# State-scan phase: a deeper buffer ring for the C rows copied out of PSUM, with its views and waits

A Trainium2 kernel in raw Bass, reviewed for correctness before it was run.

## The reference

~~~python
import numpy as np
import jax
import jax.numpy as jnp
def _softmax(x, axis=-1):
    return jax.nn.softmax(x, axis=axis)
def _gelu(x):
    return jax.nn.gelu(x, approximate=True)
def _silu(x):
    return jax.nn.silu(x)
def _sigmoid(x):
    return jax.nn.sigmoid(x)
def _layernorm(x, axis=-1, eps=1e-05):
    m = jnp.mean(x, axis=axis, keepdims=True)
    v = jnp.var(x, axis=axis, keepdims=True)
    return (x - m) / jnp.sqrt(v + eps)
def _scatter_add(tgt, idx, src, axis=0):
    return tgt.at[idx].add(src)
def _segment_sum(src, seg, n):
    return jax.ops.segment_sum(src, seg, n)
kernel_name = 'mk_recurrent_d1_jaxref_r8_fcbeb9'
def setup_inputs(seed: int=0):
    np.random.seed(seed)
    _w = jnp.asarray
    def _L0_attn_setup():
        import jax, jax.numpy as jnp
        import numpy as np
        import math
        D_MODEL = 128
        D_INNER = 256
        D_HALF = D_INNER // 2
        D_STATE = 16
        D_CONV = 4
        DT_RANK = 64
        B_SZ = 4
        L = 256
        def _dw_conv(x, w, b):
            y = jax.lax.conv_general_dilated(x, w, window_strides=(1,), padding='SAME', feature_group_count=x.shape[-1], dimension_numbers=('NWC', 'WIO', 'NWC'))
            return y + b
        def _selective_scan(u, delta, A, Bc, Cc, D):
            b, l, d = u.shape
            n = A.shape[1]
            def step(h, inp):
                d_t, u_t, B_t, C_t = inp
                dA = jnp.exp(d_t[..., None] * A)
                h = dA * h + (d_t * u_t)[..., None] * B_t[:, None, :]
                y = jnp.einsum('bdn,bn->bd', h, C_t)
                return (h, y)
            h0 = jnp.zeros((b, d, n), u.dtype)
            xs = (jnp.moveaxis(delta, 1, 0), jnp.moveaxis(u, 1, 0), jnp.moveaxis(Bc, 1, 0), jnp.moveaxis(Cc, 1, 0))
            _, ys = jax.lax.scan(step, h0, xs)
            return jnp.moveaxis(ys, 0, 1) + u * D
        key = jax.random.key(seed)
        ks = jax.random.split(key, 12)
        x = jax.random.normal(ks[0], (B_SZ, L, D_MODEL), jnp.float32)
        W_in = jax.random.normal(ks[1], (D_MODEL, D_INNER), jnp.float32) * D_MODEL ** (-0.5)
        conv_x_w = jax.random.normal(ks[2], (D_CONV, 1, D_HALF), jnp.float32) * D_CONV ** (-0.5)
        conv_x_b = jnp.zeros((D_HALF,), jnp.float32)
        conv_z_w = jax.random.normal(ks[3], (D_CONV, 1, D_HALF), jnp.float32) * D_CONV ** (-0.5)
        conv_z_b = jnp.zeros((D_HALF,), jnp.float32)
        W_xdbl = jax.random.normal(ks[4], (D_HALF, DT_RANK + 2 * D_STATE), jnp.float32) * D_HALF ** (-0.5)
        dt_init_std = DT_RANK ** (-0.5)
        W_dt = jax.random.uniform(ks[5], (DT_RANK, D_HALF), jnp.float32, -dt_init_std, dt_init_std)
        rand_vals = jax.random.uniform(ks[6], (D_HALF,))
        dt_bias = jnp.exp(rand_vals * (math.log(0.1) - math.log(0.001)) + math.log(0.001))
        dt_bias = jnp.clip(dt_bias, 0.0001)
        inv_dt = dt_bias + jnp.log(-jnp.expm1(-dt_bias))
        D = jnp.ones((D_HALF,), jnp.float32)
        W_out = jax.random.normal(ks[7], (D_INNER, D_MODEL), jnp.float32) * D_INNER ** (-0.5)
        b_out = jnp.zeros((D_MODEL,), jnp.float32)
        return dict(x=x, W_in=W_in, conv_x_w=conv_x_w, conv_x_b=conv_x_b, conv_z_w=conv_z_w, conv_z_b=conv_z_b, W_xdbl=W_xdbl, W_dt=W_dt, inv_dt=inv_dt, D=D, W_out=W_out, b_out=b_out)
    _L0_attn_in = _L0_attn_setup()
    def _L0_ffn_setup():
        import jax, jax.numpy as jnp
        import numpy as np
        DIM = 128
        DEPTH = 6
        HEADS = 16
        DIM_HEAD = 64
        WINDOW = 32
        INNER = HEADS * DIM_HEAD
        DIM_INNER = int(DIM * 4 * 2 / 3)
        QK_SCALE = 8.0
        def shift_tokens(t):
            a, s = jnp.split(t, 2, -1)
            s = jnp.pad(s, ((0, 0), (1, 0), (0, 0)))[:, :-1]
            return jnp.concatenate([a, s], -1)
        def l2norm(t):
            return t / jnp.maximum(jnp.linalg.norm(t, axis=-1, keepdims=True), 1e-12)
        def rotate_half(x):
            x1, x2 = jnp.split(x, 2, -1)
            return jnp.concatenate([-x2, x1], -1)
        def rotary_tables(n):
            half = jnp.arange(0, DIM_HEAD, 2, dtype=jnp.float32)
            inv_freq = 1.0 / 10000.0 ** (half / DIM_HEAD)
            t = jnp.arange(n, dtype=jnp.float32)
            freqs = t[:, None] * inv_freq[None, :]
            freqs = jnp.concatenate([freqs, freqs], -1)
            base_scale = (half + 0.4 * DIM_HEAD) / (1.4 * DIM_HEAD)
            power = (t - n // 2) / (WINDOW // 2)
            scale = base_scale[None, :] ** power[:, None]
            scale = jnp.concatenate([scale, scale], -1)
            return (freqs, scale)
        def local_attention(q, k, v):
            b, h, n, d = q.shape
            w = WINDOW
            nw = n // w
            bq = q.reshape(b, h, nw, w, d)
            bk = k.reshape(b, h, nw, w, d)
            bv = v.reshape(b, h, nw, w, d)
            def look(t):
                p = jnp.pad(t, ((0, 0), (0, 0), (1, 0), (0, 0), (0, 0)))
                return jnp.concatenate([p[:, :, :nw], p[:, :, 1:]], axis=3)
            bk2, bv2 = (look(bk), look(bv))
            seq = jnp.arange(n).reshape(nw, w)
            seq_p = jnp.pad(seq, ((1, 0), (0, 0)), constant_values=-1)
            jt = jnp.concatenate([seq_p[:nw], seq_p[1:]], axis=1)
            it = seq[:, :, None]
            jb = jt[:, None, :]
            mask = (it < jb) | (it > jb + w) | (jb == -1)
            sim = jnp.einsum('bhwie,bhwje->bhwij', bq, bk2) * QK_SCALE
            sim = jnp.where(mask, -jnp.finfo(sim.dtype).max, sim)
            attn = jax.nn.softmax(sim, -1)
            out = jnp.einsum('bhwij,bhwje->bhwie', attn, bv2)
            return out.reshape(b, h, n, d)
        def attn_layer(x, Wqkv, qs, ksc, Wo):
            b, n, _ = x.shape
            qkv = x @ Wqkv
            q, k, v = jnp.split(qkv, 3, -1)
            sh = lambda t: t.reshape(b, n, HEADS, DIM_HEAD).transpose(0, 2, 1, 3)
            q, k, v = (sh(q), sh(k), sh(v))
            q = l2norm(q) * qs
            k = l2norm(k) * ksc
            freqs, scale = rotary_tables(n)
            cos, sin = (jnp.cos(freqs), jnp.sin(freqs))
            q = q * cos * scale + rotate_half(q) * sin * scale
            inv = 1.0 / scale
            k = k * cos * inv + rotate_half(k) * sin * inv
            out = local_attention(q, k, v)
            out = out.transpose(0, 2, 1, 3).reshape(b, n, INNER)
            return out @ Wo
        def ffn_layer(x, g, bln, W1, b1, W2, b2):
            mu = x.mean(-1, keepdims=True)
            var = ((x - mu) ** 2).mean(-1, keepdims=True)
            xn = (x - mu) / jnp.sqrt(var + 1e-05) * g + bln
            hg = xn @ W1 + b1
            a, gate = jnp.split(hg, 2, -1)
            return a * jax.nn.gelu(gate, approximate=False) @ W2 + b2
        key = jax.random.key(seed)
        ks = jax.random.split(key, 8)
        B, N = (2, 256)
        init = lambda k, shape: jax.random.normal(k, shape, jnp.float32) * 0.02
        return {'x': jax.random.normal(ks[0], (B, N, DIM), jnp.float32), 'Wqkv': init(ks[1], (DEPTH, DIM, 3 * INNER)), 'q_scale': jnp.ones((DEPTH, DIM_HEAD), jnp.float32), 'k_scale': jnp.ones((DEPTH, DIM_HEAD), jnp.float32), 'Wo': init(ks[2], (DEPTH, INNER, DIM)), 'ln_g': jnp.ones((DEPTH, DIM), jnp.float32), 'ln_b': jnp.zeros((DEPTH, DIM), jnp.float32), 'W1': init(ks[3], (DEPTH, DIM, 2 * DIM_INNER)), 'b1': jnp.zeros((DEPTH, 2 * DIM_INNER), jnp.float32), 'W2': init(ks[4], (DEPTH, DIM_INNER, DIM)), 'b2': jnp.zeros((DEPTH, DIM), jnp.float32)}
    _L0_ffn_in = _L0_ffn_setup()
    _d = {'L0_attn_x': _L0_attn_in['x'], 'L0_attn_W_in': _L0_attn_in['W_in'], 'L0_attn_conv_x_w': _L0_attn_in['conv_x_w'], 'L0_attn_conv_x_b': _L0_attn_in['conv_x_b'], 'L0_attn_conv_z_w': _L0_attn_in['conv_z_w'], 'L0_attn_conv_z_b': _L0_attn_in['conv_z_b'], 'L0_attn_W_xdbl': _L0_attn_in['W_xdbl'], 'L0_attn_W_dt': _L0_attn_in['W_dt'], 'L0_attn_inv_dt': _L0_attn_in['inv_dt'], 'L0_attn_D': _L0_attn_in['D'], 'L0_attn_W_out': _L0_attn_in['W_out'], 'L0_attn_b_out': _L0_attn_in['b_out'], 'L0_ffn_Wqkv': _L0_ffn_in['Wqkv'], 'L0_ffn_q_scale': _L0_ffn_in['q_scale'], 'L0_ffn_k_scale': _L0_ffn_in['k_scale'], 'L0_ffn_Wo': _L0_ffn_in['Wo'], 'L0_ffn_ln_g': _L0_ffn_in['ln_g'], 'L0_ffn_ln_b': _L0_ffn_in['ln_b'], 'L0_ffn_W1': _L0_ffn_in['W1'], 'L0_ffn_b1': _L0_ffn_in['b1'], 'L0_ffn_W2': _L0_ffn_in['W2'], 'L0_ffn_b2': _L0_ffn_in['b2']}
    _x0 = _d['L0_attn_x']
    _d['L0_attn_x'] = jax.random.normal(jax.random.fold_in(jax.random.key(seed), 1), (16, 256, 128), dtype=_x0.dtype)
    del _x0
    return _d
def reference(L0_attn_x, L0_attn_W_in, L0_attn_conv_x_w, L0_attn_conv_x_b, L0_attn_conv_z_w, L0_attn_conv_z_b, L0_attn_W_xdbl, L0_attn_W_dt, L0_attn_inv_dt, L0_attn_D, L0_attn_W_out, L0_attn_b_out, L0_ffn_Wqkv, L0_ffn_q_scale, L0_ffn_k_scale, L0_ffn_Wo, L0_ffn_ln_g, L0_ffn_ln_b, L0_ffn_W1, L0_ffn_b1, L0_ffn_W2, L0_ffn_b2):
    def _L0_attn_ref(x, W_in, conv_x_w, conv_x_b, conv_z_w, conv_z_b, W_xdbl, W_dt, inv_dt, D, W_out, b_out):
        import jax, jax.numpy as jnp
        import numpy as np
        import math
        D_MODEL = 128
        D_INNER = 256
        D_HALF = D_INNER // 2
        D_STATE = 16
        D_CONV = 4
        DT_RANK = 64
        B_SZ = 4
        L = 256
        def _dw_conv(x, w, b):
            y = jax.lax.conv_general_dilated(x, w, window_strides=(1,), padding='SAME', feature_group_count=x.shape[-1], dimension_numbers=('NWC', 'WIO', 'NWC'))
            return y + b
        def _selective_scan(u, delta, A, Bc, Cc, D):
            b, l, d = u.shape
            n = A.shape[1]
            def step(h, inp):
                d_t, u_t, B_t, C_t = inp
                dA = jnp.exp(d_t[..., None] * A)
                h = dA * h + (d_t * u_t)[..., None] * B_t[:, None, :]
                y = jnp.einsum('bdn,bn->bd', h, C_t)
                return (h, y)
            h0 = jnp.zeros((b, d, n), u.dtype)
            xs = (jnp.moveaxis(delta, 1, 0), jnp.moveaxis(u, 1, 0), jnp.moveaxis(Bc, 1, 0), jnp.moveaxis(Cc, 1, 0))
            _, ys = jax.lax.scan(step, h0, xs)
            return jnp.moveaxis(ys, 0, 1) + u * D
        xz = x @ W_in
        xs, z = jnp.split(xz, 2, axis=-1)
        A = -jnp.tile(jnp.arange(1, D_STATE + 1, dtype=jnp.float32), (D_HALF, 1))
        xs = jax.nn.silu(_dw_conv(xs, conv_x_w, conv_x_b))
        z = jax.nn.silu(_dw_conv(z, conv_z_w, conv_z_b))
        x_dbl = xs @ W_xdbl
        dt_low, Bc, Cc = jnp.split(x_dbl, [DT_RANK, DT_RANK + D_STATE], axis=-1)
        dt = dt_low @ W_dt + inv_dt
        delta = jax.nn.softplus(dt + inv_dt)
        y = _selective_scan(xs, delta, A, Bc, Cc, D)
        y = jnp.concatenate([y, z], axis=-1)
        return y @ W_out + b_out
    def _L0_ffn_ref(x, Wqkv, q_scale, k_scale, Wo, ln_g, ln_b, W1, b1, W2, b2):
        import jax, jax.numpy as jnp
        import numpy as np
        DIM = 128
        DEPTH = 6
        HEADS = 16
        DIM_HEAD = 64
        WINDOW = 32
        INNER = HEADS * DIM_HEAD
        DIM_INNER = int(DIM * 4 * 2 / 3)
        QK_SCALE = 8.0
        def shift_tokens(t):
            a, s = jnp.split(t, 2, -1)
            s = jnp.pad(s, ((0, 0), (1, 0), (0, 0)))[:, :-1]
            return jnp.concatenate([a, s], -1)
        def l2norm(t):
            return t / jnp.maximum(jnp.linalg.norm(t, axis=-1, keepdims=True), 1e-12)
        def rotate_half(x):
            x1, x2 = jnp.split(x, 2, -1)
            return jnp.concatenate([-x2, x1], -1)
        def rotary_tables(n):
            half = jnp.arange(0, DIM_HEAD, 2, dtype=jnp.float32)
            inv_freq = 1.0 / 10000.0 ** (half / DIM_HEAD)
            t = jnp.arange(n, dtype=jnp.float32)
            freqs = t[:, None] * inv_freq[None, :]
            freqs = jnp.concatenate([freqs, freqs], -1)
            base_scale = (half + 0.4 * DIM_HEAD) / (1.4 * DIM_HEAD)
            power = (t - n // 2) / (WINDOW // 2)
            scale = base_scale[None, :] ** power[:, None]
            scale = jnp.concatenate([scale, scale], -1)
            return (freqs, scale)
        def local_attention(q, k, v):
            b, h, n, d = q.shape
            w = WINDOW
            nw = n // w
            bq = q.reshape(b, h, nw, w, d)
            bk = k.reshape(b, h, nw, w, d)
            bv = v.reshape(b, h, nw, w, d)
            def look(t):
                p = jnp.pad(t, ((0, 0), (0, 0), (1, 0), (0, 0), (0, 0)))
                return jnp.concatenate([p[:, :, :nw], p[:, :, 1:]], axis=3)
            bk2, bv2 = (look(bk), look(bv))
            seq = jnp.arange(n).reshape(nw, w)
            seq_p = jnp.pad(seq, ((1, 0), (0, 0)), constant_values=-1)
            jt = jnp.concatenate([seq_p[:nw], seq_p[1:]], axis=1)
            it = seq[:, :, None]
            jb = jt[:, None, :]
            mask = (it < jb) | (it > jb + w) | (jb == -1)
            sim = jnp.einsum('bhwie,bhwje->bhwij', bq, bk2) * QK_SCALE
            sim = jnp.where(mask, -jnp.finfo(sim.dtype).max, sim)
            attn = jax.nn.softmax(sim, -1)
            out = jnp.einsum('bhwij,bhwje->bhwie', attn, bv2)
            return out.reshape(b, h, n, d)
        def attn_layer(x, Wqkv, qs, ksc, Wo):
            b, n, _ = x.shape
            qkv = x @ Wqkv
            q, k, v = jnp.split(qkv, 3, -1)
            sh = lambda t: t.reshape(b, n, HEADS, DIM_HEAD).transpose(0, 2, 1, 3)
            q, k, v = (sh(q), sh(k), sh(v))
            q = l2norm(q) * qs
            k = l2norm(k) * ksc
            freqs, scale = rotary_tables(n)
            cos, sin = (jnp.cos(freqs), jnp.sin(freqs))
            q = q * cos * scale + rotate_half(q) * sin * scale
            inv = 1.0 / scale
            k = k * cos * inv + rotate_half(k) * sin * inv
            out = local_attention(q, k, v)
            out = out.transpose(0, 2, 1, 3).reshape(b, n, INNER)
            return out @ Wo
        def ffn_layer(x, g, bln, W1, b1, W2, b2):
            mu = x.mean(-1, keepdims=True)
            var = ((x - mu) ** 2).mean(-1, keepdims=True)
            xn = (x - mu) / jnp.sqrt(var + 1e-05) * g + bln
            hg = xn @ W1 + b1
            a, gate = jnp.split(hg, 2, -1)
            return a * jax.nn.gelu(gate, approximate=False) @ W2 + b2
        for i in range(DEPTH):
            x = attn_layer(shift_tokens(x), Wqkv[i], q_scale[i], k_scale[i], Wo[i]) + x
            x = ffn_layer(shift_tokens(x), ln_g[i], ln_b[i], W1[i], b1[i], W2[i], b2[i]) + x
        return x
    x = L0_attn_x
    xn = _layernorm(x, axis=-1)
    s = _L0_attn_ref(xn, L0_attn_W_in, L0_attn_conv_x_w, L0_attn_conv_x_b, L0_attn_conv_z_w, L0_attn_conv_z_b, L0_attn_W_xdbl, L0_attn_W_dt, L0_attn_inv_dt, L0_attn_D, L0_attn_W_out, L0_attn_b_out)
    g = _silu(_L0_ffn_ref(xn, L0_ffn_Wqkv, L0_ffn_q_scale, L0_ffn_k_scale, L0_ffn_Wo, L0_ffn_ln_g, L0_ffn_ln_b, L0_ffn_W1, L0_ffn_b1, L0_ffn_W2, L0_ffn_b2))
    x = x + s * g
    return x
_drawn_inputs = setup_inputs
def setup_inputs(seed=0):
    import zlib
    import numpy as np
    out = dict(_drawn_inputs(seed))
    spreads = {'L0_attn_conv_x_b': (0.0, 0.325),
     'L0_attn_conv_z_b': (0.0, 2.0),
     'L0_attn_D': (1.0, 0.6),
     'L0_attn_b_out': (0.0, 2.0),
     'L0_ffn_q_scale': (1.0, 0.6),
     'L0_ffn_k_scale': (1.0, 0.6),
     'L0_ffn_ln_g': (1.0, 0.6),
     'L0_ffn_ln_b': (0.0, 0.8),
     'L0_ffn_b1': (0.0, 0.8),
     'L0_ffn_b2': (0.0, 0.1)}
    factors = {'L0_attn_W_xdbl': 5.262,
     'L0_attn_W_dt': 8.0,
     'L0_attn_inv_dt': 7.51,
     'L0_ffn_W1': 5.052,
     'L0_ffn_W2': 4.97,
     'L0_attn_conv_z_w': 8.0}
    for name, (base, spread) in spreads.items():
        noise = np.random.default_rng([zlib.crc32(name.encode()), seed]).standard_normal(out[name].shape)
        drawn = base * np.exp(spread * noise) if base else spread * noise
        out[name] = jnp.asarray(drawn.astype(out[name].dtype))
    for name, factor in factors.items():
        out[name] = (out[name] * factor).astype(out[name].dtype)
    return out
~~~

## The kernel before

This version passed the check below.

Parts that the change does not touch are left out, as marked.

~~~python
from contextlib import ExitStack
import numpy as np
import concourse.bass as bass
from concourse import mybir
ALU = mybir.AluOpType
ACT = mybir.ActivationFunctionType
AX_X = mybir.AxisListType.X
F32 = mybir.dt.float32
F32R = mybir.dt.float32r
P = 128
BATCH, SEQ, DIM = 16, 256, 128
TOKENS = BATCH * SEQ
GB = 2
GT = GB * SEQ
GROUPS = TOKENS // GT
TILES = TOKENS // P
DEPTH, HEADS, DH, WINDOW = 6, 16, 64, 32
INNER = HEADS * DH
PAIRS = HEADS // 2
FF = int(DIM * 4 * 2 / 3)
FCH = [(0, 128), (128, 128), (256, FF - 256)]
D_STATE, DT_RANK, D_CONV = 16, 64, 4
QK_SCALE = 8.0
MASKED = -1e30
R_LOG2 = 24
NBLK = 2 * PAIRS
STEPS = PAIRS * GB
UW = 2 * P + WINDOW
V_QS, V_KS, V_G, V_B, V_B2, V_B1A, V_B1G, NVEC = 0, 1, 2, 3, 4, 5, 8, 11
M_CXW, M_CZW, M_CXB, M_CZB, M_DT2, M_D, M_BO, NMV = 0, 4, 8, 9, 10, 11, 12, 13
CREDIT = 1
NH = 4
VW = INNER // 4
QUADS = PAIRS // 2
KSLOT = 2
NSQ = 8
KUP = float(2 ** (R_LOG2 // 2))
ITEMS = DEPTH * GROUPS
CHUNKS = 8
WC = 512
W1C = FF
ROLES = ("prev2", "prev", "cur", "next")
BANK_STEPS = [[("prev2", "dn", 0, 4), ("next", "qk", 0, 5)],
              [("next", "qk", 1, 5)],
              [("prev", "wo", 0, 6), ("next", "qk", 2, 5)],
              [("next", "qk", 3, 5)],
              [("cur", "rqT", 1, 4), ("next", "qk", 4, 5)],
              [("next", "qk", 5, 5)],
              [("next", "qk", 6, 4)],
              [("prev", "cen", 0, 6), ("next", "qk", 7, 5)],
              [("next", "qk", 8, 4), ("prev", "var", 0, 6)],
              [("next", "qk", 9, 5)],
              [("next", "qk", 10, 4)],
              [("next", "rqT", 0, 6), ("next", "qk", 11, 5)],
              [("prev", "g", 0, 4), ("next", "qk", 12, 5)],
              [("prev", "g", 1, 6), ("prev", "g", 2, 4), ("next", "qk", 13, 5)],
              [("prev", "a", 0, 6), ("prev", "a", 1, 4), ("next", "qk", 14, 5)],
              [("next", "qk", 15, 5), ("prev", "a", 2, 6)]]
WO_STEP, NWO = 2, 4
V_STEPS = {1: ("cur", 4), 3: ("cur", 5), 5: ("cur", 6), 7: ("cur", 7),
           9: ("next", 0), 11: ("next", 1), 13: ("next", 2), 15: ("next", 3)}
QUAD_STEPS = {1: ("cur", 3), 5: ("next", 0), 8: ("next", 1), 13: ("next", 2)}
SPREAD_STEPS = {0: ("cur", 3), 4: ("cur", 4), 5: ("cur", 5), 7: ("cur", 6), 9: ("cur", 7),
                11: ("next", 0), 12: ("next", 1), 14: ("next", 2)}
SCALE_STEPS = {13: [("next", 0)], 15: [("next", 1)], 1: [("cur", 2)], 3: [("cur", 3)], 6: [("cur", 4)],
               8: [("cur", 5)], 10: [("cur", 6)], 12: [("cur", 7)]}
SCORE_TILES = [(0, 0, 0), (1, 32, 32), (2, P, P - WINDOW), (3, P + 64, P + 32)]
HALVES = np.arange(DH).reshape(2, DH // 2).T.reshape(-1)
BANK_USES = [use for step in BANK_STEPS for use in step]
BANK_OF = {use[1:3]: use[3] for use in BANK_USES}
def build(nc, x_in, W_in, W_xdbl, W_dt, W_out, mvec, Wqkv, Wo, W1, W2, lvec, tabs_c, mask_c, ident_c,
          headsum_c, statepick_c, out):
    ctx = ExitStack()
    with ctx:
        def sb(name, shape, dt=F32):
            return ctx.enter_context(nc.sbuf_tensor(name, shape, dt))
        def sem(name):
            return ctx.enter_context(nc.semaphore(name))
        xT = sb("xT", [P, TOKENS])
        rot = sb("rot", [P, 2 * PAIRS, GT])
        wide = sb("wide", [P, PAIRS, GT])
        sq = sb("sq", [P, NSQ, GT])
        vtok = sb("vtok", [P, 4, INNER])
        wqk_h = sb("wqk_h", [P, NBLK, P], F32R)
        wqk_l = sb("wqk_l", [P, NBLK, P], F32R)
        wv_h = sb("wv_h", [P, INNER], F32R)
        wv_l = sb("wv_l", [P, INNER], F32R)
        w1_h = sb("w1_h", [P, 2 * FF], F32R)
        w1_l = sb("w1_l", [P, 2 * FF], F32R)
        w2 = sb("w2", [P, 3, P])
        raw = sb("raw", [P, 2, WC])
        wo = sb("wo", [P, PAIRS, P])
        xh = sb("xh", [P, 2, GB, SEQ], F32R)
        xl = sb("xl", [P, 2, GB, SEQ], F32R)
        ab = sb("ab", [P, 2, 2, GT])
        swp = sb("swp", [P, 2, GT])
        sm = sb("sm", [P, 2, 2, UW])
        pr = sb("pr", [P, 4, 2, UW])
        pt = sb("pt", [P, 4, 2, 2, P + WINDOW])
        rkb = sb("rkb", [P, KSLOT, GT])
        rkb_r = rkb[:, :, :].bitcast(F32R)
        xn_h = sb("xn_h", [P, GT], F32R)
        xn_l = sb("xn_l", [P, GT], F32R)
        gg = sb("gg", [P, 3, GT])
        xs, xn = gg[:, 0, :], gg[:, 1, :]
        tab = sb("tab", [P, 4, SEQ])
        ltab = sb("ltab", [P, 4, SEQ])
        mask = sb("mask", [P, UW])
        ident = sb("ident", [P, P])
        headsum = sb("headsum", [P, 2, 32])
# ... lines 111 to 122 left out
        mv = sb("mv", [P, NMV])
        st = rsum[:, 0:4 * TILES].rearrange("p (a t) -> p a t", t=TILES)
        eps = sb("eps", [P, 1])
        bank = [ctx.enter_context(nc.psum_tensor(f"bank{i}", [P, GT], F32)) for i in range(8)]
        k_dram = nc.dram_tensor("k_scratch", (2, 2, 4, GT), F32, kind="Internal").ap()
        s_dram = nc.dram_tensor("s_scratch", (P, TOKENS), F32, kind="Internal").ap()
        rotw = rot[:, :, :].rearrange("p a n -> p (a n)")
        wide_f = wide[:, :, :].rearrange("p a n -> p (a n)")
        vt_f = vtok[:, :, :].rearrange("p a n -> p (a n)")
        mx = bank[1][:, UW:UW + 4].rearrange("p (t i) -> p t i", t=2)
        xtok = rotw[:, 0:TOKENS].rearrange("p (t c) -> p t c", c=DIM)
        xsq = rotw[:, TOKENS:2 * TOKENS].rearrange("p (t c) -> p t c", c=DIM)
        statepick = vt_f[:, 0:32 * P].rearrange("p (n c) -> p n c", c=P)
        pick_B, pick_C = wqk_h, wqk_l
        xd_h = (rkb_r[0:96, 0, :], xn_h[0:96, :])
        xd_l = (rkb_r[0:96, 1, :], xn_l[0:96, :])
        w_in = ab[:, 0, 0, 0:2 * P]
        w_xdbl = ab[:, 0, 1, 0:DT_RANK + 2 * D_STATE]
        w_dt = ab[:, 1, 0, 0:P]
        w_out = ab[:, 1, 1, 0:2 * P]
        PADW = SEQ + D_CONV - 1
        pad_x = sm[:, 0, :, 0:PADW]
        pad_z = sm[:, 1, :, 0:PADW]
        ct = [rot[:, i, :] for i in range(4)]
        u, z_act, delta, du = ([rot[:, i, :], rot[:, i + 1, :]] for i in (4, 6, 9, 11))
        xd, yy = rot[:, 8, :], rot[:, 13, :]
        sp = [rot[:, 14 + i, :] for i in range(2)]
        hst = [wide[:, i, :] for i in range(NH)]
        hC = [wide[:, NH + i, :] for i in range(4)]
        s_out = gg[:, 2, :]
        dA = [sq[:, i, :] for i in range(4)]
        dBu = [sq[:, 4 + i, :] for i in range(4)]
        B_sb = [pr[:, i, :, 0:SEQ] for i in range(2)]
        C_sb = [gg[:, i, :] for i in range(2)]
        consts_in = sem("consts_in")
        xtok_in = sem("xtok_in")
        link = {e: sem(f"{e}_link") for e in ("dve", "act")}
        ln0_mean = sem("ln0_mean")
        ln0_sq = sem("ln0_sq")
        ln0_var = sem("ln0_var")
        ln0_rstd = sem("ln0_rstd")
        ln0_xn = sem("ln0_xn")
        ln0_tr = sem("ln0_tr")
        ln0_xT = sem("ln0_xT")
        consts_made = sem("consts_made")
        m_proj, m_pad, m_conv, m_silu, m_xdbl, m_xd = (sem(f"m_{n}") for n in ("proj", "pad", "conv", "silu", "xdbl", "xd"))
        m_dt, m_soft, m_soft2, m_softl, m_delta, m_B, m_C = (
            sem(f"m_{n}") for n in ("dt", "soft", "soft2", "softl", "delta", "B", "C"))
        m_Bs, m_Cs, m_dA, m_dBu, m_scan, m_hC, m_acc, m_y, m_s, m_sout, m_sdma = (
            sem(f"m_{n}") for n in ("Bs", "Cs", "dA", "dBu", "scan", "hC", "acc", "y", "s", "sout", "sdma"))
        m_cv, m_rl, m_du = (sem(f"m_{n}") for n in ("cv", "rl", "du"))
        m_xh, m_xsplit = sem("m_xh"), sem("m_xsplit")
        raw_in = [sem(f"raw_in_{r}") for r in range(2)]
        wo_in, w2_in = sem("wo_in"), sem("w2_in")
        w_hi, w_lo = sem("w_hi"), sem("w_lo")
        lv_ok, lvq_ok = sem("lv_ok"), sem("lvq_ok")
        x_hi, x_split = sem("x_hi"), sem("x_split")
        swap_in = [sem(f"swap_in_{r}") for r in range(2)]
        qk_proj, qk_sq, qk_mul, qk_rot = sem("qk_proj"), sem("qk_sq"), sem("qk_mul"), sem("qk_rot")
        sq_part, sq_clamp, r_ln, r_exp = (sem(n) for n in ("sq_part", "sq_clamp", "r_ln", "r_exp"))
        k_kept = sem("k_kept")
        kb_in = [sem(f"kb_in_{r}") for r in range(KSLOT)]
        v_proj, v_sb = sem("v_proj"), sem("v_sb")
        rq_T, rq_sb = sem("rq_T"), sem("rq_sb")
        k_norm = sem("k_norm")
        sc_ps, sc_max, sc_bias, p_exp, p_rden, p_norm, p_T, p_Tsb, o_ps, o_sb = (
            sem(n) for n in ("sc_ps", "sc_max", "sc_bias", "p_exp", "p_rden", "p_norm", "p_T", "p_Tsb", "o_ps", "o_sb"))
# ... lines 190 to 196 left out
        NCONST = 11
# ... lines 198 to 203 left out
        def held(eng, n):
            if not isinstance(n, int):
                eng.to_reg(n)
            return n
        class Bases:
            def __init__(self, eng, it, credited, plain=()):
# ... lines 210 to 215 left out
        def use_bank(kind, i):
            return bank[BANK_OF[kind, i]]
        def group_of(role, o):
            return o[ROLES.index(role)]
        def flow(eng, turn, credited, plain=()):
            def bases(it):
                return Bases(eng, it, credited, plain)
            def layer(l):
                with eng.Fori(0, 2) as h:
# ... lines 225 to 230 left out
            turn(bases(0), (None, None, 0, 1), 0, (None, None, 2), "", 0)
            turn(bases(1), (None, -1, 0, 1), 1, (None, 0, 3), "start", 0)
            with eng.Fori(0, DEPTH - 1) as l:
                layer(l)
                for k, kind in enumerate(("load", "T0", "T1", "T2")):
                    turn(bases(eng.snap(l * GROUPS + (6 + k))), (-2, -1, 0, 1), k % 2,
                         ((4 + k) % GROUPS, (5 + k) % GROUPS, k % GROUPS), kind, l)
            l = DEPTH - 1
            layer(l)
            turn(bases(ITEMS - 2), (-2, -1, 0, 1), 0, (4, 5, None), "", l)
            turn(bases(ITEMS - 1), (-2, -1, 0, None), 1, (5, 6, None), "", l)
            turn(bases(ITEMS), (-2, -1, None, None), 0, (6, 7, None), "", l)
            turn(bases(ITEMS + 1), (-2, None, None, None), 1, (7, None, None), "", l)
        def head_scale(t, p, b):
            m = p % 4 // 2
            return t[:, p // 4, 2 * b:2 * b + 2, p % 2, 2 * m:2 * m + 2]
        def three_pass(eng, o, wh, wl, ah, al):
            eng.matmul(o, wh, ah, start=True, stop=False)
            eng.matmul(o, wl, ah, start=False, stop=False)
            return eng.matmul(o, wh, al, start=False, stop=True)
        def after(eng, what, g, per, k):
            if not isinstance(g, int):
                eng.wait_ge(what, eng.snap(g * per + k))
            elif g * per + k > 0:
                eng.wait_ge(what, g * per + k)
        def state_groups(eng, group):
            group(0, 0, True)
            with eng.Fori(0, (GROUPS - 2) // 2) as h:
                group(eng.snap(h * 2 + 1), 1, True)
                group(eng.snap(h * 2 + 2), 0, True)
            group(GROUPS - 1, 1, False)
        def settle(eng):
            eng.wait_ge(consts_made, 1)
        def seqs(ap):
            return ap.rearrange("p (b t) -> p b t", b=GB)
        def qk_chunk(t, a):
            return t[:, :, :].rearrange("p (r a) c -> p r (a c)", r=2)[:, :, 2 * P * a:2 * P * a + 2 * P]
        def chunk_views(c):
            if c in (0, 2, 3, 4):
                a = max(c - 1, 0)
                return (raw[:, c % 2, :].rearrange("p (r n) -> p r n", r=2), qk_chunk(wqk_h, a), qk_chunk(wqk_l, a))
            if c in (1, 5):
                cols = slice(WC * (c // 5), WC * (c // 5) + WC)
                return raw[:, c % 2, :], wv_h[:, cols], wv_l[:, cols]
            cols = slice(FF * (c - 6), FF * (c - 6) + FF)
            return raw[:, c % 2, 0:FF], w1_h[:, cols], w1_l[:, cols]
        @block.sync
        def _(sp_e):
            sp_e.dma_start(xtok, x_in.rearrange("b (t p) c -> p (b t) c", p=P)).then_inc(xtok_in, 16)
            for dst, src in ((ident[:, :], ident_c), (w_in, W_in), (mv[:, :], mvec),
                             (w_xdbl, W_xdbl), (w_dt[0:DT_RANK, :], W_dt),
                             (w_out[:, :].rearrange("p (t c) -> p t c", t=2), W_out.rearrange("(t p) c -> p t c", p=P)),
                             (statepick[0:96, :, :], statepick_c), (lv_all[:, :], lvec),
                             (tab[:, :, :], tabs_c), (mask[:, :], mask_c), (headsum[:, :, :], headsum_c)):
                sp_e.dma_start(dst, src).then_inc(consts_in, 16)
            with sp_e.Fori(0, GROUPS) as g:
                sp_e.wait_ge(m_sout, g + 1)
                sp_e.dma_start(s_dram[:, bass.ds(g * GT, GT)], s_out).then_inc(m_sdma, 16)
            sp_e.wait_ge(m_sdma, 16 * GROUPS)
            def load_chunk(layer, c):
                done = sp_e.snap(layer * CHUNKS + (c - 1)) if not isinstance(layer, int) else layer * CHUNKS + c - 1
                if not isinstance(layer, int) or done > 0:
                    sp_e.wait_ge(w_lo, done)
                if c in (0, 2, 3, 4):
                    a = max(c - 1, 0)
                    for r in range(2):
                        cols = slice(INNER * r + 2 * P * a, INNER * r + 2 * P * a + 2 * P)
                        sp_e.dma_start(raw[:, c % 2, 2 * P * r:2 * P * r + 2 * P],
# ... lines 299 to 316 left out
            def turn(n, o, par, gs, kind, l):
# ... lines 318 to 344 left out
                def shift(q):
                    added = held(sp_e, n.n[1] + (q + 1))
                    src = seqs(xT[:, bass.ds(gs[1] * GT, GT)])
                    sp_e.wait_ge(at_add, added)
                    sp_e.dma_start(seqs(xs)[0:64], src[0:64]).then_inc(xs_in, 16)
                    sp_e.dma_start(seqs(xs)[64:128, :, 1:SEQ], src[64:128, :, 0:SEQ - 1]).then_inc(xs_in, 16)
                for s in range(16):
                    if nxt is not None:
# ... lines 353 to 385 left out
        def _(pe):
# ... lines 387 to 413 left out
            def add_state(n, g):
                after(pe, m_hC, g, D_STATE, n + 1)
                if n == 0:
                    after(pe, m_y, g, 1, 0)
                pe.matmul(bank[7][:, :], ident[:, :], hC[n % 4], start=(n == 0), stop=(n == D_STATE - 1)).then_inc(m_acc, 1)
            def state_out(g, par):
                after(pe, m_y, g, 1, 1)
                pe.matmul(bank[0][:, :], w_out[:, 0:P], yy, start=True, stop=False)
                pe.matmul(bank[0][:, :], w_out[:, P:2 * P], z_act[par], start=False, stop=True).then_inc(m_s, 1)
            def group(g, par, more):
                before = g - 1 if isinstance(g, int) else pe.snap(g - 1)
                following = g + 1 if isinstance(g, int) else pe.snap(g + 1)
                after(pe, m_xsplit, g, 1, 1)
                for n in range(D_STATE):
                    after(pe, m_Bs, g, D_STATE, n - 1)
                    pe.matmul(bank[4 + n % 2 * 2][:, :], pick_B[0:96, n, :], xd_h[par], start=True, stop=False)
                    pe.matmul(bank[4 + n % 2 * 2][:, :], pick_B[0:96, n, :], xd_l[par], start=False, stop=True).then_inc(m_B, 1)
                    after(pe, m_Cs, g, D_STATE, n)
                    pe.matmul(bank[5][:, :], pick_C[0:96, n, :], xd_h[par], start=True, stop=False)
                    pe.matmul(bank[5][:, :], pick_C[0:96, n, :], xd_l[par], start=False, stop=True).then_inc(m_C, 1)
# ... lines 434 to 451 left out
            def turn(n, o, par, gs, kind, l):
# ... lines 453 to 455 left out
                def free_bank(k):
# ... lines 457 to 459 left out
                    for b in range(k - 1, k - 1 - len(BANK_USES), -1):
                        role, what, i, bk = BANK_USES[b]
                        q = group_of(role, o) if b >= 0 else before[role]
                        if bk == BANK_USES[k][3] and q is not None:
                            read, base, per = reader[what]
                            pe.wait_ge(read, base + (q * per + i + 1))
                            return
                def q_norms(h, q, bk):
                    norms = held(pe, n2 + (2 * q + h + 1))
# ... lines 469 to 508 left out
                def scores(s):
# ... lines 510 to 515 left out
                    pe.wait_ge(sc_bias, used)
                    c0 = b * SEQ
                    for half, c, k0 in SCORE_TILES:
                        part = slice(64 * (half % 2), 64 * (half % 2) + 64)
# ... lines 520 to 524 left out
                def transpose_probs(e, q):
                    pe.wait_ge(p_norm, n16 + (16 * q + e + 1))
                    pe.wait_ge(p_Tsb, n16 + (16 * q + e))
                    for i in range(2):
                        pe.transpose(bank[2][:, 256 * i:256 * i + P], pr[:, e % 4, i, 0:P], ident[:, :])
                        mm = pe.transpose(bank[2][:, 256 * i + P:256 * i + 2 * P],
                                          pr[:, e % 4, i, P + WINDOW:UW], ident[:, :])
                    mm.then_inc(p_T, 1)
                def outputs(s, p, q):
# ... lines 534 to 538 left out
                    for b in range(2):
                        e = 2 * p + b
                        c0 = b * SEQ
                        for t in range(2):
                            cols = slice(c0, c0 + P + WINDOW) if t == 0 else slice(c0 + P, c0 + SEQ)
                            for i in range(2):
                                ch = slice((2 * p + i) * DH, (2 * p + i) * DH + DH)
# ... lines 546 to 571 left out
                def down(c, q):
# ... lines 573 to 575 left out
                    pe.wait_ge(f_h, n3 + (3 * q + c + 1))
                    mm = pe.matmul(use_bank("dn", 0)[:, :], w2[0:cn, c, :], gg[0:cn, c, :], start=(c == 0), stop=(c == 2))
                    if c == 2:
                        mm.then_inc(f_dn, 1)
# ... lines 580 to 629 left out
        def _(act):
# ... lines 631 to 638 left out
            def prelude(part, g, par):
                if part == "pads":
                    for i, pad in enumerate((pad_x, pad_z)):
                        after(act, m_proj, g, 2, i + 1)
                        after(act, m_conv, g, 2, i - 1)
                        act.activation(pad[:, :, 1:1 + SEQ], seqs(bank[i][:, :]), ACT.Copy).then_inc(m_pad, 1)
                if part == "silu":
                    after(act, m_y, g, 1, -1)
                    after(act, m_s, g, 1, -1)
                    for i, o in enumerate((u[par], z_act[par])):
                        after(act, m_conv, g, 2, i + 1)
                        act.activation(o, ct[i], ACT.Silu).then_inc(m_silu, 1)
                    act.preload_act_table_set("natural_log_exp_and_others")
                if part == "xd":
                    after(act, m_xdbl, g, 1, 1)
                    after(act, m_dt, g, 1, 0)
                    act.activation(xd[0:96, :], bank[2][0:96, :], ACT.Copy).then_inc(m_xd, 1)
                    act.activation(xd_h[par], bank[2][0:96, :], ACT.Copy).then_inc(m_xh, 1)
                if part == "soft":
                    after(act, m_dt, g, 1, 1)
                    after(act, m_delta, g, 1, 0)
                    act.activation(sp[0], bank[3][:, :], ACT.Abs, bias=mv[:, M_DT2:M_DT2 + 1]).then_inc(m_soft, 1)
                    after(act, m_soft, g, 1, 1)
                    act.activation(sp[1], sp[0], ACT.Exp, scale=-1.0).then_inc(m_soft2, 1)
                    after(act, m_soft2, g, 1, 1)
                    act.activation(sp[0], sp[1], ACT.Ln, bias=1.0).then_inc(m_softl, 1)
            def state_out(g):
                after(act, m_s, g, 1, 1)
                after(act, m_sdma, g, 16, 0)
                act.activation(s_out, bank[0][:, :], ACT.Identity, bias=mv[:, M_BO:M_BO + 1]).then_inc(m_sout, 1)
            def group(g, par, more):
                before = g - 1 if isinstance(g, int) else act.snap(g - 1)
                following = g + 1 if isinstance(g, int) else act.snap(g + 1)
                after(act, m_delta, g, 1, 1)
                for n in range(D_STATE):
                    after(act, m_B, g, D_STATE, n + 1)
                    after(act, m_dBu, g, D_STATE, n - 1)
                    act.activation(B_sb[n % 2], seqs(bank[4 + n % 2 * 2][:, :]), ACT.Copy).then_inc(m_Bs, 1)
                    after(act, m_scan, g, D_STATE, n - 3)
                    act.activation(seqs(dA[n % 4])[:, :, 1:SEQ], seqs(delta[par])[:, :, 1:SEQ], ACT.Exp,
                                   scale=-float(n + 1)).then_inc(m_dA, 1)
                    after(act, m_C, g, D_STATE, n + 1)
                    after(act, m_hC, g, D_STATE, n - 1)
                    act.activation(C_sb[n % 2], bank[5][:, :], ACT.Copy).then_inc(m_Cs, 1)
                    if n == 5 and (not isinstance(g, int) or g > 0):
                        state_out(before)
                    if more and n in (2, 7, 9, 12):
                        prelude({2: "pads", 7: "silu", 9: "xd", 12: "soft"}[n], following, 1 - par)
            for part in ("pads", "silu", "xd", "soft"):
                prelude(part, 0, 0)
            state_groups(act, group)
            state_out(GROUPS - 1)
            def split_high(layer, c):
                total = 112 if c % 2 == 0 else 80
                due = {0: 32, 2: 64, 4: 96, 6: 112, 1: 16, 3: 48, 5: 64, 7: 80}[c]
                landed = held(act, total * layer + due if isinstance(layer, int) else act.snap(layer * total + due))
                settle(act)
                act.wait_ge(raw_in[c % 2], landed)
                src, hi, _ = chunk_views(c)
                act.activation(hi, src, ACT.Copy).then_inc(w_hi, 1)
            def turn(n, o, par, gs, kind, l):
                prev2, prev, cur, nxt = o
                n1, n2, n3, n4, n8, n16 = (n.n[k] for k in (1, 2, 3, 4, 8, 16))
                nl = act.snap(l + 1) if kind in ("T0", "T2") else None
                def square(j, q):
                    act.wait_ge(qk_mul, n16 + (16 * q + j + 1))
                    if j % 4 == 0 and (cur is not None or j >= 8):
                        act.wait_ge(sq_part, n4 + (4 * q + j // 4 - 1))
                    act.activation(sq[:, j % NSQ, :], use_bank("qk", j)[:, :], ACT.Square).then_inc(qk_sq, 1)
                def probabilities(s):
                    p, b = s // 2, s % 2
                    act.wait_ge(sc_bias, n16 + (s + 1))
                    if s >= 4 or prev is not None:
                        act.wait_ge(p_T, n16 + (s - 3))
                        act.wait_ge(p_Tsb, n16 + (s - 3))
                    for i in range(2):
                        for t in range(2):
                            cs = slice(0, P) if t == 0 else slice(P, UW)
                            ins = act.activation(pr[:, s % 4, i, cs], sm[:, s % 2, i, cs], ACT.Exp,
                                                 bias=nb[:, s, t, i:i + 1], scale=head_scale(rq, p, b)[:, t, i:i + 1],
                                                 accum_out=den[:, s, t, i:i + 1])
                    ins.then_inc(p_exp, 1)
                def copy_outputs(p, q):
                    act.wait_ge(o_ps, n8 + (8 * q + p + 1))
                    if q == cur and prev is not None:
                        act.wait_ge(at_out, n4 + (4 * (q - 1) + p // 2 + 1))
                    act.activation(wide[:, p, :], bank[3][:, :], ACT.Copy).then_inc(o_sb, 1)
                def copy_v(i, q):
                    c, b = i // 2, i % 2
                    act.wait_ge(v_proj, n8 + (8 * q + i + 1))
                    act.activation(vtok[:, 2 * b:2 * b + 2, c * VW:c * VW + VW],
                                   bank[3][:, :].rearrange("p (t c) -> p t c", t=2), ACT.Copy).then_inc(v_sb, 1)
                def norms(h, q, ln):
                    if q is not None:
# ... lines 733 to 743 left out
                def gate(c, q):
                    cn = FCH[c][1]
                    act.wait_ge(f_g, n3 + (3 * q + c + 1))
                    act.activation(gg[0:cn, c, :], use_bank("g", c)[0:cn, :], ACT.Identity,
                                   bias=lv[0:cn, V_B1G + c:V_B1G + c + 1]).then_inc(f_gcp, 1)
                def gelu(q):
                    for c in range(3):
                        cn = FCH[c][1]
                        act.wait_ge(f_gcp, n3 + (3 * q + c + 1))
                        act.activation(gg[0:cn, c, :], gg[0:cn, c, :], ACT.Gelu).then_inc(f_gelu, 1)
                    act.preload_act_table_set("natural_log_exp_and_others")
                if kind == "T0":
# ... lines 756 to 759 left out
                for s in range(16):
# ... lines 761 to 770 left out
                    if s == 7 and prev is not None:
                        act.wait_ge(f_cen, n1 + (prev + 1))
                        act.activation(xs, use_bank("cen", 0)[:, :], ACT.Square).then_inc(f_sq, 1)
                        act.activation(xn, use_bank("cen", 0)[:, :], ACT.Copy).then_inc(f_xc, 1)
                    if s == 9 and (nxt is not None or prev is not None):
                        norms(0, nxt, prev)
# ... lines 777 to 788 left out
                    if s == 10 and prev is not None:
                        act.wait_ge(f_gb, n1 + (prev + 1))
                        act.activation(xn_h[:, :], xn, ACT.Copy).then_inc(f_hi, 1)
            act.preload_act_table_set("natural_log_exp_and_others")
            for c in range(CHUNKS):
# ... lines 794 to 802 left out
        def _(pool):
            for i, c in enumerate(credited):
                pool.memset(credit[:, i:i + 1], 0.0).then_inc(c, CREDIT)
            def weigh(n, g, par):
                after(pool, m_scan, g, D_STATE, n + 1)
                after(pool, m_Cs, g, D_STATE, n + 1)
                after(pool, m_acc, g, D_STATE, n - 3)
                pool.tensor_tensor(hC[n % 4], hst[n % NH], C_sb[n % 2], ALU.mult).then_inc(m_hC, 1)
            def group(g, par, more):
                before = g - 1 if isinstance(g, int) else pool.snap(g - 1)
                after(pool, m_du, g, 1, 1)
                for n in range(D_STATE):
                    after(pool, m_Bs, g, D_STATE, n + 1)
                    after(pool, m_scan, g, D_STATE, n - 3)
                    pool.tensor_tensor(seqs(dBu[n % 4]), seqs(du[par]), B_sb[n % 2], ALU.mult).then_inc(m_dBu, 1)
                    if n >= 1:
                        weigh(n - 1, g, par)
                    elif not isinstance(g, int) or g > 0:
                        weigh(D_STATE - 1, before, 1 - par)
            state_groups(pool, group)
            weigh(D_STATE - 1, GROUPS - 1, 1)
            def turn(n, o, par, gs, kind, l):
                prev2, prev, cur, nxt = o
                n1, n2, n8, n16 = (n.n[k] for k in (1, 2, 8, 16))
                z128, z256 = n.z[128], n.z[256]
                def normalise(e, q):
# ... lines 829 to 831 left out
                    for i in range(2):
                        for t in range(2):
                            cs = slice(0, P) if t == 0 else slice(P, UW)
                            ins = pool.tensor_scalar(pr[:, e % 4, i, cs], pr[:, e % 4, i, cs],
                                                     rden[:, e, t, i:i + 1], 1.0, ALU.mult, ALU.mult)
                    ins.then_inc(p_norm, 1)
# ... lines 838 to 883 left out
        def _(dve):
# ... lines 885 to 892 left out
            for pad in (pad_x, pad_z):
                dve.memset(pad[:, :, 0:1], 0.0)
                dve.memset(pad[:, :, 1 + SEQ:PADW], 0.0)
            dve.wait_ge(xtok_in, 16)
            linked(dve.tensor_reduce(st[:, 0, :], xtok, AX_X, ALU.add))
# ... lines 898 to 910 left out
            dve.tensor_scalar(center_w[:, :], ident[:, :], 1.0 / DIM, None, ALU.subtract)
            dve.tensor_copy(pick_B[0:96, :, :], statepick[0:96, 0:D_STATE, :])
            dve.tensor_copy(pick_C[0:96, :, :], statepick[0:96, D_STATE:2 * D_STATE, :])
            dve.tensor_scalar(mv[:, M_DT2:M_DT2 + 1], mv[:, M_DT2:M_DT2 + 1], 2.0, None, ALU.mult).then_inc(consts_made, 1)
            dve.wait_ge(consts_made, 1)
            dve.wait_ge(ln0_xT, GROUPS)
            for i in range(4):
                dve.memset(seqs(dA[i])[:, :, 0:1], 0.0)
            def prelude(part, g, par):
                if part[:4] == "conv":
                    i, k0 = int(part[4]), int(part[5])
                    pad, w0, b0 = ((pad_x, M_CXW, M_CXB), (pad_z, M_CZW, M_CZB))[i]
                    if k0 == 0:
                        after(dve, m_pad, g, 2, i + 1)
                        dve.tensor_scalar(seqs(ct[2 + i]), pad[:, :, 0:SEQ], mv[:, w0:w0 + 1], mv[:, b0:b0 + 1],
                                          ALU.mult, ALU.add).then_inc(m_cv, 1)
                        after(dve, m_silu, g, 2, i - 1)
                    for k in (1,) if k0 == 0 else (2, 3):
                        src, dst = (ct[2 + i], ct[i]) if k % 2 else (ct[i], ct[2 + i])
                        after(dve, m_cv, g, 6, i * 3 + k)
                        ins = dve.scalar_tensor_tensor(seqs(dst), pad[:, :, k:k + SEQ], mv[:, w0 + k:w0 + k + 1],
                                                       seqs(src), ALU.mult, ALU.add)
                        ins.then_inc(m_cv if k < D_CONV - 1 else m_conv, 1)
                if part == "xlow":
# ... lines 935 to 948 left out
            def skip(g, par):
                after(dve, m_acc, g, D_STATE, D_STATE)
                after(dve, m_s, g, 1, 0)
                dve.scalar_tensor_tensor(yy, u[par], mv[:, M_D:M_D + 1], bank[7][:, :], ALU.mult, ALU.add).then_inc(m_y, 1)
            PARTS = {3: ("conv00",), 4: ("conv02",), 5: ("conv10",), 6: ("conv12",), 10: ("xlow",), 12: ("relu",),
                     14: ("delta",)}
            def group(g, par, more):
                before = g - 1 if isinstance(g, int) else dve.snap(g - 1)
                following = g + 1 if isinstance(g, int) else dve.snap(g + 1)
                for n in range(D_STATE):
                    after(dve, m_dA, g, D_STATE, n + 1)
                    after(dve, m_dBu, g, D_STATE, n + 1)
                    after(dve, m_hC, g, D_STATE, n - 3)
                    dve.tensor_tensor_scan(hst[n % NH], dA[n % 4], dBu[n % 4], 0.0,
                                           ALU.mult, ALU.add).then_inc(m_scan, 1)
# ... lines 964 to 991 left out
            def split_high_x(g, buf):
                src = seqs(xT[:, bass.ds(g * GT, GT)])
                dve.tensor_copy(xh[0:64, buf, :, :], src[0:64])
                dve.tensor_copy(xh[64:128, buf, :, 1:SEQ], src[64:128, :, 0:SEQ - 1]).then_inc(x_hi, 1)
            def split_low_x(g, buf, count, half):
                src = seqs(xT[:, bass.ds(g * GT, GT)])
                if half == 0:
                    dve.wait_ge(x_hi, count)
                    dve.tensor_tensor(xl[0:64, buf, :, :], src[0:64], xh[0:64, buf, :, :].bitcast(F32), ALU.subtract)
                else:
                    dve.tensor_tensor(xl[64:128, buf, :, 1:SEQ], src[64:128, :, 0:SEQ - 1],
                                      xh[64:128, buf, :, 1:SEQ].bitcast(F32), ALU.subtract).then_inc(x_split, 1)
            def turn(n, o, par, gs, kind, l):
                prev2, prev, cur, nxt = o
# ... lines 1006 to 1008 left out
                def products(j, q):
# ... lines 1010 to 1012 left out
                    for i in range(2):
                        ins = dve.tensor_tensor(seqs(ab[:, j % 2, i, :]), seqs(use_bank("qk", j)[:, :]),
                                                ltab[:, 2 * (j % 2) + i:2 * (j % 2) + i + 1, :]
                                                .to_broadcast([P, GB, SEQ]), ALU.mult)
                    ins.then_inc(qk_mul, 1)
                def scale_q(h, q):
# ... lines 1019 to 1035 left out
                def copy_probs(e, q):
                    dve.wait_ge(p_T, n16 + (16 * q + e + 1))
                    if q == -1 or e >= 4 or prev is not None:
                        dve.wait_ge(o_ps, n8 + (8 * q + e // 2 - 1))
                    dve.transpose(pt[96:128, e % 4, :, 0, P:P + WINDOW], pr[0:32, e % 4, :, P:P + WINDOW])
                    dve.tensor_copy(pt[:, e % 4, :, :, 0:P],
                                    bank[2][:, :].rearrange("p (i t c) -> p i t c", i=2, t=2)).then_inc(p_Tsb, 1)
# ... lines 1043 to 1065 left out
                def gated(c, q):
# ... lines 1067 to 1069 left out
                    dve.scalar_tensor_tensor(gg[0:cn, c, :], use_bank("a", c)[0:cn, :], lv[0:cn, V_B1A + c:V_B1A + c + 1],
                                             gg[0:cn, c, :], ALU.add, ALU.mult).then_inc(f_h, 1)
                for s in range(16):
                    if s < 2 and prev is not None:
# ... lines 1074 to 1143 left out
def constants():
# ... lines 1145 to 1151 left out
    f = np.tile(freqs, (1, 4)).T
    s = np.tile(scale, (1, 4)).T
# ... lines 1154 to 1180 left out
def kernel(**inputs):
# ... lines 1182 to 1184 left out
    A, F = "L0_attn_", "L0_ffn_"
# ... lines 1186 to 1189 left out
    for l in range(DEPTH):
        qs, ks, b1 = i[F + "q_scale"][l][HALVES], i[F + "k_scale"][l][HALVES], i[F + "b1"][l]
        lay.append(columns(np.tile(qs, 2), np.tile(ks, 2),
# ... lines 1193 to 1200 left out
    aps = {n: nc.dram_tensor(n, a.shape, mybir.dt.from_np(a.dtype), kind="ExternalInput").ap()
           for n, a in arrays.items()}
    out = nc.dram_tensor("out", (BATCH, SEQ, DIM), F32, kind="ExternalOutput").ap()
# ... lines 1204 to 1207 left out
~~~

## The change

The scalar engine copies each state's broadcast C row from PSUM bank 5 into SBUF, and the Pool engine multiplies that row with the scanned state. The change deepens this buffer from two slots to four by adding the two unused `pr` slots to the two `gg` slots. The scalar engine can then run further ahead of Pool, so its wait on `m_hC` is relaxed from `n - 1` to `n - 3`. Because the `pr` slots are strided by `UW`, every slot is viewed as (sequence, time), the `gg` slots through `seqs`, which moves up so that it is defined before use.

~~~diff
--- before.py
+++ after.py
@@ -73,8 +73,10 @@
     ctx = ExitStack()
     with ctx:
         def sb(name, shape, dt=F32):
             return ctx.enter_context(nc.sbuf_tensor(name, shape, dt))
+        def seqs(ap):
+            return ap.rearrange("p (b t) -> p b t", b=GB)
         def sem(name):
             return ctx.enter_context(nc.semaphore(name))
         xT = sb("xT", [P, TOKENS])
         rot = sb("rot", [P, 2 * PAIRS, GT])
@@ -152,9 +154,9 @@
         s_out = gg[:, 2, :]
         dA = [sq[:, i, :] for i in range(4)]
         dBu = [sq[:, 4 + i, :] for i in range(4)]
         B_sb = [pr[:, i, :, 0:SEQ] for i in range(2)]
-        C_sb = [gg[:, i, :] for i in range(2)]
+        C_sb = [pr[:, 2 + i, :, 0:SEQ] for i in range(2)] + [seqs(gg[:, i, :]) for i in range(2)]
         consts_in = sem("consts_in")
         xtok_in = sem("xtok_in")
         link = {e: sem(f"{e}_link") for e in ("dve", "act")}
         ln0_mean = sem("ln0_mean")
@@ -260,10 +262,8 @@
                 group(eng.snap(h * 2 + 2), 0, True)
             group(GROUPS - 1, 1, False)
         def settle(eng):
             eng.wait_ge(consts_made, 1)
-        def seqs(ap):
-            return ap.rearrange("p (b t) -> p b t", b=GB)
         def qk_chunk(t, a):
             return t[:, :, :].rearrange("p (r a) c -> p r (a c)", r=2)[:, :, 2 * P * a:2 * P * a + 2 * P]
         def chunk_views(c):
             if c in (0, 2, 3, 4):
@@ -677,10 +677,10 @@
                     after(act, m_scan, g, D_STATE, n - 3)
                     act.activation(seqs(dA[n % 4])[:, :, 1:SEQ], seqs(delta[par])[:, :, 1:SEQ], ACT.Exp,
                                    scale=-float(n + 1)).then_inc(m_dA, 1)
                     after(act, m_C, g, D_STATE, n + 1)
-                    after(act, m_hC, g, D_STATE, n - 1)
-                    act.activation(C_sb[n % 2], bank[5][:, :], ACT.Copy).then_inc(m_Cs, 1)
+                    after(act, m_hC, g, D_STATE, n - 3)
+                    act.activation(C_sb[n % 4], seqs(bank[5][:, :]), ACT.Copy).then_inc(m_Cs, 1)
                     if n == 5 and (not isinstance(g, int) or g > 0):
                         state_out(before)
                     if more and n in (2, 7, 9, 12):
                         prelude({2: "pads", 7: "silu", 9: "xd", 12: "soft"}[n], following, 1 - par)
~~~

## The check

The check is the build for the chip, then a run in the instruction-level simulator with its race detector on. The run must end, and the outputs must be finite and agree with the reference within bounds. The ways it can end:

A. it passes
B. a data race: two accesses to the same memory (SBUF, PSUM or DRAM) that nothing orders, a PSUM bank conflict among them
C. a semaphore race: a wait that different increments can meet, or an increment or clear that is not ordered with a wait and can change what the wait sees
D. deadlock or hang: instructions wait on each other for ever, whether the build finds the cycle, the simulator stops, or the run times out
E. NaN or inf turns up in an output or on the way
F. wrong values: finite, but they differ from the reference by more than the check allows
G. a read of memory that was never written or still holds another tile's data, or an access out of bounds
H. the build refuses the kernel: no space, an operand or instruction that the hardware rules do not allow, or a check of the builder such as low-precision accumulation
I. the chip stops the program with an error

## The review, before the run

**Least trusted place: the consumer of `C_sb`.** The change edits the slot list and the ACT producer. The only visible reader is `weigh` on Pool, and no hunk touches it: `pool.tensor_tensor(hC[n % 4], hst[n % NH], C_sb[n % 2], ALU.mult)`. That leaves two disagreements.

**1. Shape.**
- `hC[i]` is `wide[:, NH + i, :]` and `hst[i]` is `wide[:, i, :]`, both [128, 512].
- Every `C_sb` slot is now [128, 2, 256]. Slots 0 and 1, the only ones `weigh` picks, are `pr[:, 2 + i, :, 0:SEQ]` with row step `UW` = 288, so they cannot be viewed flat.
- The `tensor_tensor` therefore has a rank-2 output and first input against a rank-3 second input. The counts agree at 512 per partition, but the shapes do not, and they do not broadcast.
- Every other visible elementwise call matches shapes explicitly. Examples are `pool.tensor_tensor(seqs(dBu[n % 4]), seqs(du[par]), B_sb[n % 2], ...)` and the new ACT line with `seqs(bank[5][:, :])`.
- If the builder compares shapes, the first `weigh` stops the build. If it compares only element counts, the next fault decides.

**2. Slot index.**
- ACT puts row n in slot n % 4, while Pool takes slot n % 2.
- For n = 0 and 1 they agree. For n = 2 Pool reads slot 0, which holds row 0; for n = 3 it reads row 1. Slots 2 and 3 are never read.
- Half of the 16 states in each group get the wrong C, or a row being overwritten, so y would be wrong.

**Ordering under the mixed indices.**
- At n = 4 ACT rewrites slot 0 after `after(act, m_hC, g, D_STATE, n - 3)`, which is a count of 16g+1. That covers weigh(0).
- weigh(2) also reads slot 0 and would need a count of 16g+3.
- ACT's other waits at n = 4, apart from those on PE, are `m_dBu` at 16g+3, covering dBu(2), and `m_scan` at 16g+1. Pool issues weigh(2) after dBu(3), so neither covers it.
- The remaining path is through PE: C(4) could follow an `add_state(2)` that waits for `m_hC` at 16g+3. That holds only if PE's `add_state` lags by one state, and its call is in lines left out. With a lag of two or more, ACT's write and Pool's read are unordered, which is a data race.
- The same pair recurs at n = 8 and n = 12, and across groups as weigh(14) against the next group's n = 0.

**Checked and found sound**
- Had the reader used n % 4, `n - 3` would be the right credit: writing slot n % 4 needs weigh(n-4), which is count n - 3.
- Semaphore totals are unchanged: `m_Cs`, `m_hC` and `m_acc` still rise 16 times per group. A wait was only relaxed, so no new deadlock appears.
- Bank 5: C(n) still waits `after(pe, m_Cs, g, D_STATE, n)` before overwriting, so ACT has finished reading the previous row.
- `pr` slots 2 and 3 do not overlap `B_sb` (slots 0 and 1) or `s_out` (`gg[:, 2, :]`).
- Handover to the attention phase: ACT's last `state_out` waits `m_s`, which follows `m_y`, all 16 `m_acc` and all `m_hC`. Later writes to `pr` by `probabilities` come after Pool's last read.
- Uninitialised reads: slots 0 and 1 are written at n = 0 and 1, before `weigh` uses them through `m_Cs`. No NaN is expected.
- `seqs` uses only `GB`, so moving its definition earlier is harmless. `seqs(gg[:, i, :])` is a valid [128, 2, 256] view.
- dtypes stay fp32, and Pool touches no PSUM.

A pass would require `weigh` to match the new ring, and it does not. The open question is what reports first. The consistent care for equal shapes elsewhere favours a refusal of the mixed-rank operands. If that is accepted, the race detector is next, and wrong values would follow if PE happens to order the pair.

Chances: A 2%, B 37%, C 1%, D 1%, E 1%, F 12%, G 1%, H 44%, I 1%.

Forecast: H.

## The result

The version failed with a data race.

~~~text
RaceCondition: Single-core race (core 0)
WRITE(pr) without proper synchronization with prior op READ(pr) which is Pool instruction #59, but this WRITE is only synchronized with Pool instructions through #56.
Prior Instruction I-15025 :  PL TensorTensor wait:S[m_Cs]>=3 out=[dt.float32@wide_set+3072:[[4096, 128], [1, 512]]] in=[dt.float32@wide_set+1024:[[4096, 128], [1, 512]], dt.float32@pr_set+1152:[[2304, 128], [288, 2], [1, 256]]] op=AluOpType.mult  update:S[m_hC]++1
Current Instruction I-10553 : ACT Activation wait:S[m_hC]>=1 out=[dt.float32@pr_set+1152:[[2304, 128], [288, 2], [1, 256]]] in=[dt.float32@bank5_set:[[512, 128], [1, 512]], 0, 1, 0] func=ActivationFunctionType.Copy  update:S[m_Cs]++1
~~~

## The repair

A later version passed the same check. Against the failing version:

~~~diff
--- before.py
+++ after.py
@@ -801,19 +801,19 @@
                 act.activation(ab[:, 0, 0, :], xT[:, bass.ds(g * GT, GT)], ACT.Silu).then_inc(g_silu, 1)
         @block.gpsimd
         def _(pool):
             for i, c in enumerate(credited):
                 pool.memset(credit[:, i:i + 1], 0.0).then_inc(c, CREDIT)
             def weigh(n, g, par):
                 after(pool, m_scan, g, D_STATE, n + 1)
                 after(pool, m_Cs, g, D_STATE, n + 1)
                 after(pool, m_acc, g, D_STATE, n - 3)
-                pool.tensor_tensor(hC[n % 4], hst[n % NH], C_sb[n % 2], ALU.mult).then_inc(m_hC, 1)
+                pool.tensor_tensor(seqs(hC[n % 4]), seqs(hst[n % NH]), C_sb[n % 4], ALU.mult).then_inc(m_hC, 1)
             def group(g, par, more):
                 before = g - 1 if isinstance(g, int) else pool.snap(g - 1)
                 after(pool, m_du, g, 1, 1)
                 for n in range(D_STATE):
                     after(pool, m_Bs, g, D_STATE, n + 1)
                     after(pool, m_scan, g, D_STATE, n - 3)
                     pool.tensor_tensor(seqs(dBu[n % 4]), seqs(du[par]), B_sb[n % 2], ALU.mult).then_inc(m_dBu, 1)
                     if n >= 1:
                         weigh(n - 1, g, par)
~~~

## Why

The change gave `C_sb` four slots and moved the writer to them. The only printed reader stayed on two.

- **Writer, on ACT:** `act.activation(C_sb[n % 4], seqs(bank[5][:, :]), ACT.Copy)`, after `after(act, m_hC, g, D_STATE, n - 3)`.
- **Reader, on Pool, in `weigh`:** `pool.tensor_tensor(hC[n % 4], hst[n % NH], C_sb[n % 2], ALU.mult)`.

**Decoding the message.**
- A `pr` row holds 4 × 2 × 288 = 2304 elements, so offset 1152 is the start of slot 2. That is `C_sb[0]` in the new list.
- The Pool instruction writes `wide_set+3072`, which is `wide` slot 6, or `hC[2]`. It reads `wide_set+1024`, which is `hst[2]`, and it waits for `m_Cs` at 3, which is n + 1. It is therefore `weigh(2)` of group 0, reading slot 0 because 2 % 2 = 0.
- The ACT instruction writes the same slot and waits for `m_hC` at 1, which is n − 3 in group 0. It is therefore the copy at n = 4, since 4 % 4 = 0.

**Why nothing orders them.** A count of 1 on `m_hC` guarantees only that `weigh(0)` is done. `weigh(2)` raises the count to 3. At n = 4 ACT also waits for `m_dBu` at 3, which covers `dBu(2)`. Pool issues `dBu(2)`, `weigh(1)`, `dBu(3)`, `weigh(2)` in that order, so this wait stops short as well.

If only engine instructions are numbered, `dBu(2)` is #56 and `weigh(2)` is #59, which fits the message. The numbering rule is not shown. A path through PE's `add_state` was possible in principle. The report shows that none covered `weigh(2)`.

**A second effect of the same mismatch.** Row 2 is written to slot 2, but Pool reads slot 0 for it. That slot holds row 0, or row 4 if ACT has already overwritten it. The states with n % 4 equal to 2 or 3, 8 of the 16 in each group, get a wrong C row. The run stopped at the race, so the wrong values themselves were not run.

**The repair.** `C_sb[n % 2]` becomes `C_sb[n % 4]`, and this is the cure. The reader of slot n % 4 before ACT's write at n is now `weigh(n - 4)`, which brings `m_hC` to 16g + n − 3, exactly the count that ACT waits for. This holds across groups too: at n = 0 the count 16g − 3 is `weigh(12)` of the group before, which used slot 0. Each row is now also read from the slot in which it was written.

Wrapping `hC` and `hst` in `seqs` has nothing to do with the race. It gives the operands the same (sequence, time) shape as the slot. The failing version's instruction is printed with mixed ranks, [1, 512] against [288, 2] and [1, 256], and it got as far as the race detector. Both patterns name 512 elements in the same order. Whether the index change alone would pass is not run.

Putting the wait back to `n - 1` without changing the index would order this pair, since a count of 3 covers `weigh(2)`. Pool would still read the wrong rows, so that would only quiet the race (not run).

## On a chip

Yes. The overview page of the Trainium skill says that the engines run in parallel and that unsynchronised access to the same memory is a real hazard, so ACT could overwrite the row while Pool reads it. By the code the harm does not depend on timing: at n = 2 Pool gets row 0, row 4 or a mixture, never row 2 (not run on a chip).

## The review in hindsight

The review named the cause and the exact pair: ACT's write of slot 0 at n = 4 with a count of 16g+1 against `weigh(2)`, which needs 16g+3. It then forecast H, with B second at 37%.

The step that went wrong is "The consistent care for equal shapes elsewhere favours a refusal of the mixed-rank operands." It assumed that matching shapes elsewhere reflect a rule of the builder. No printed line or page states such a rule, and both patterns hold 512 elements per partition. No printed line settled the question the other way either. The refusal was therefore a guess, while the race had been counted out from quoted waits, with only the PE path through left-out lines still open. The counted fault deserved the forecast.

## What to carry to other kernels

When a ring gets deeper, find every producer and consumer of the buffer and check that all of them use the new modulus. Check that the count of a relaxed credit such as `n - 3` reaches the last reader of the slot, or that another wait covers that reader. Compute for concrete n, the first reuse of each slot and the step across a group boundary among them, which slot is written, which instruction last read it, and which semaphore count proves that read finished. Tightening the wait alone can order the accesses and still leave the reader on the wrong slot.
